# A change to a kernel

A Trainium2 kernel in raw Bass. Each change is traced through the code before it is run; then its result is given, and at the end why.

## The inputs

From the reference program:

~~~python
kernel_name = 'mk_decoder_postln_d1_seqx_r8_0e14db'
~~~

The reference program's inputs, by name, type and shape:

~~~text
x: float32 [32, 56, 128]
ctx_1024: float32 [32, 1500, 128]
L0_attn_w_attn: float32 [128, 384]
L0_attn_b_attn: float32 [384]
L0_attn_w_proj: float32 [128, 128]
L0_attn_b_proj: float32 [128]
L0_xattn_wq: float32 [128, 128]
L0_xattn_wk: float32 [128, 128]
L0_xattn_wv: float32 [128, 128]
L0_xattn_wo: float32 [128, 128]
L0_xattn_rel_bias: float32 [32, 16]
L0_ffn_w1_w: float32 [512, 128]
L0_ffn_w1_s: float32 [512]
L0_ffn_w2_w: float32 [512, 128]
L0_ffn_w2_s: float32 [512]
L0_ffn_h1_w: float32 [512, 512]
L0_ffn_h1_s: float32 [512]
L0_ffn_h2_w: float32 [512, 512]
L0_ffn_h2_s: float32 [512]
L0_ffn_w3_w: float32 [128, 512]
L0_ffn_w3_s: float32 [128]
~~~

## The kernel

This version passes the check below. Parts that the changes do not touch are left out, as marked.

~~~python
from contextlib import ExitStack
import numpy as np
import concourse.bass as bass
from concourse import mybir
F32 = mybir.dt.float32
BF16 = mybir.dt.bfloat16
ALU = mybir.AluOpType
ACT = mybir.ActivationFunctionType
AX = mybir.AxisListType
B, T, C, S = 32, 56, 128, 1500
H, DH = 16, 8
HID = 512
P = 128
EPS = 1e-5
TOK = B * T
GB = 8
NG = B // GB
GT = GB * T
TT = 2 * T
NTG = GT // TT
PAIRS = H // 2
SLOTS = 6
KRUNS = (3, 2, 1)
QPART = (0, 0, 0, 1, 1, 2)
ROWS = 2 * SLOTS * DH
C_ROW = ROWS
M_ROW = ROWS + 3
AUG = ROWS + 6
HT = H * T
HALF = HT // 2
ST = -(-S // P)
CH = 500
NCH = S // CH
RING = 3
BODY = 6
TRIPS = 4
NEAR = 146
URANGE = NEAR + T - 1
VG = 6
A_COLS, B_COLS = 3 * T, 2 * T
PIECES = 5
MASKED = -10000000000.0
LOWEST = -3.0e38
def st_rows(j):
    return min(P, S - j * P)
class Shared:
    pass
def stack_k(sp, d, m, u, signal):
    r = u % RING
    for a in range(2):
        row = a * SLOTS * DH
        for parts in KRUNS:
            sp.dma_start(m.kst[row:row + parts * DH, r, :, :],
                         d["kparts"][r, a, 0:parts, :, :].rearrange("i (e p) s -> (i e) p s", e=DH)).then_inc(signal, 16)
            row += parts * DH
def stack_q(sp, d, m, n, u, signal):
    for a in range(2):
        sp.dma_start(m.qst[a * SLOTS * DH:(a + 1) * SLOTS * DH, u % RING, :, a * T:(a + 1) * T],
                     d["qslots"][a, :, :, bass.ds(n * T, T)].rearrange(
                         "i (e p) t -> (i e) p t", e=DH)).then_inc(signal, 16)
def self_attention_block(nc, d, m):
    with ExitStack() as ctx:
        sem = lambda n: ctx.enter_context(nc.semaphore("sa_" + n))
        sb = lambda n, sh, dt=F32: ctx.enter_context(nc.sbuf_tensor(n, sh, dt))
        xt = m.xh[:, 0, :]
        qt, kt, at, qrest = (m.xh[:, i, :].rearrange("p (g n) -> p g n", g=NG) for i in (1, 2, 3, 4))
        res = m.x1[:, :, :].rearrange("p (g i) c -> p g i c", g=NG)
        wqkv, wproj, wq = sb("wqkv", [C, 3 * C]), sb("wproj", [C, C]), sb("wq", [C, C])
        bqk, bv, bproj, mask = sb("bqk", [C, 2]), sb("bv", [T, C]), sb("bproj", [TT, C]), sb("mask", [T, T])
        v = sb("v", [T, NG, GB, C])
        sc = sb("sc", [T, NG, GB, T])
        x1t = qt
        pt = at[0:T, :, :]
        smx, ssum, srec = sb("smx", [T, NG, GB]), sb("ssum", [T, NG, GB]), sb("srec", [T, NG, GB])
        stats, mv = sb("stats", [TT, NG, NTG, 6]), sb("mv", [TT, NG, NTG, 2])
        sd, rstd = sb("sd", [TT, NG, NTG]), sb("rstd", [TT, NG, NTG])
        qpart = sb("qpart", [C, 3, TOK], BF16)
# ... lines 78 to 84 left out
        wk, kpart = sb("wk0", [C, C]), sb("kpart0", [C, 3, S], BF16)
        ps = ctx.enter_context(nc.psum_tensor("sa_ps", [P, 8, 512], F32))
# ... lines 87 to 95 left out
        s_wk, s_kp, s_kf, s_kr, s_kw, s_kl = (sem(n) for n in ("wk", "kp", "kf", "kr", "kw", "kl"))
        block = ctx.enter_context(nc.Block())
        K_AT, K_BANK = {0: 0, 3: 1, 5: 2}, (6, 6, 2)
        NEAR_AT = {6: 0, 7: 1}
        def schedule(stages):
            number = {"pt": 2, "x1": 4, 6: 5}
            for tau in range(NG + 5):
                yield tau, "start"
                for st in stages:
                    if 0 <= tau - number.get(st, st) < NG:
                        yield tau - number.get(st, st), st
        NLD = 16 * 9
        @block.sync
        def _(sp):
            sp.dma_start(rel[:, :], d["rel_bias"]).then_inc(s_ur, 16)
            sp.dma_start(onehot[:, :], d["onehot"]).then_inc(s_ur, 16)
            sp.dma_start(wk[:, :], d["wk"]).then_inc(s_wk, 16)
            sp.dma_start(ctxt[0], d["ctxT"][0:C, :]).then_inc(s_cx[0], 16)
            for dst, src in ((wqkv, d["w_attn"]), (bqk, d["b_qk"]), (wproj, d["w_proj"]),
                             (wq, d["wq"]), (mask, d["mask"])):
                sp.dma_start(dst[:, :], src).then_inc(s_ld, 16)
            sp.dma_start(xt, d["xT"]).then_inc(s_ld, 16)
            sp.dma_start(bv[:, :], d["b_v"].broadcast_to([T, C])).then_inc(s_ld, 16)
            sp.dma_start(bproj[:, :], d["b_proj"].broadcast_to([TT, C])).then_inc(s_ld, 16)
            sp.dma_start(m.ident[:, :], d["ident"]).then_inc(s_ld, 16)
            sp.dma_start(m.x1[:, :, :], d["x"].rearrange("(i p) c -> p i c", p=TT)).then_inc(s_xn, 16)
            sp.dma_start(far[:, :], d["rel_bias"][31:32, :]).then_inc(s_far, 16)
            sp.wait_ge(s_ue, 1)
            sp.dma_start(d["skew"], u_sb[:, :].unsqueeze(1).broadcast_to([H, T, URANGE])).then_inc(s_ud, 16)
            sp.dma_start(ctxt[1], d["ctxT"][C:2 * C, :]).then_inc(s_cx[1], 16)
            sp.wait_ge(s_mem, 2)
            sp.dma_start(m.kst[ROWS:AUG, :, :, :].rearrange("k r p (a s) -> k (r p a) s", a=2),
                         ones[:, :].unsqueeze(1).broadcast_to([AUG - ROWS, 2 * RING * PAIRS, S // 2])).then_inc(s_kz, 16)
            sp.wait_ge(s_fd, 4)
            for r in range(RING):
                sp.dma_start(m.qst[C_ROW:C_ROW + 3, r, :, :].rearrange("i p c -> i (p c)"),
                             c_parts[:, :, :]).then_inc(s_kz, 16)
            sp.wait_ge(s_ud, 16)
            skewed = d["skew"].rearrange("(p a) t u -> a p (t u)", a=2)
            for a in range(2):
                src = skewed[a][:, T - 1:T - 1 + T * (URANGE - 1)].rearrange("p (t u) -> t p u", t=T)
                sp.dma_start(m.near_nat[a * T:(a + 1) * T, :, :], src[:, :, 0:NEAR]).then_inc(s_un, 16)
            for n in range(RING):
                sp.wait_ge(s_kr, 3 * n + 3)
                if n == 0:
                    sp.dma_start(ctxt[0], d["ctxT"][2 * C:3 * C, :]).then_inc(s_cx[2], 16)
                for i in range(3):
                    sp.dma_start(d["kparts"][n, :, i, :, :], kpart[:, i, :]).then_inc(s_kw, 16)
                sp.wait_ge(s_kw, 48 * (n + 1))
                stack_k(sp, d, m, n, s_kl)
            for g in range(NG):
                sp.wait_ge(s_q3, g + 1)
                for slot, i in enumerate(QPART):
                    sp.dma_start(d["qslots"][:, slot, :, g * GT:(g + 1) * GT],
                                 qpart[:, i, g * GT:(g + 1) * GT]).then_inc(m.s_qd[g], 16)
                if g == 0:
                    sp.wait_ge(m.s_qd[0], 16 * SLOTS)
                    for n in range(RING):
                        stack_q(sp, d, m, n, n, s_ql)
            sp.wait_ge(s_ql, 32 * RING)
            sp.wait_ge(s_kz, 16 * (1 + RING))
            sp.wait_ge(s_kl, 96 * RING)
        @block.gpsimd
        def _(pool):
            nc.gpsimd.memset(m.qst[:, :, :, :], 0.0).then_inc(s_mem, 1)
            nc.gpsimd.memset(ones[:, :], 1.0).then_inc(s_mem, 1)
            nc.gpsimd.memset(eps[:, :], EPS).then_inc(s_xb, 1)
            for n in range(RING):
                pool.wait_ge(s_kf, 3 * n + 3)
                nc.gpsimd.tensor_tensor(kpart[:, 1, :], k_left, kpart[:, 0, :], ALU.subtract).then_inc(s_kr, 1)
                pool.wait_ge(s_kr, 3 * n + 1)
                nc.gpsimd.tensor_tensor(k_left, k_left, kpart[:, 0, :], ALU.subtract).then_inc(s_kr, 1)
                pool.wait_ge(s_kr, 3 * n + 2)
                nc.gpsimd.tensor_tensor(kpart[:, 2, :], k_left, kpart[:, 1, :], ALU.subtract).then_inc(s_kr, 1)
                if n == 0:
                    pool.wait_ge(s_ld, NLD)
                    pool.wait_ge(s_xn, 16)
                    nc.gpsimd.tensor_tensor(m.x1[:, :, :], m.x1[:, :, :],
                                            bproj[:, :].unsqueeze(1).broadcast_to([TT, NG * NTG, C]),
                                            ALU.add).then_inc(s_xb, 1)
                    pool.wait_ge(s_xb, 2)
            pool.wait_ge(s_kr, 3 * RING)
            nc.gpsimd.memset(m.vals[:, :, :, :], 1.0).then_inc(s_mem, 1)
# ... lines 179 to 272 left out
        def _(act):
            for g, st in schedule((5, 0, 3, 1, 4, 6)):
                if st == "start" and g in K_AT:
                    n = K_AT[g]
                    if n:
                        act.wait_ge(s_kw, 48 * n)
                        act.wait_ge(s_kr, 3 * n)
                    for c in range(NCH):
                        act.wait_ge(s_kp, 3 * n + c + 1)
                        cols, src = slice(c * CH, (c + 1) * CH), ps[:, K_BANK[n] + c % 2, 0:CH]
                        nc.scalar.copy(kpart[:, 0, cols], src)
                        nc.scalar.copy(k_left[:, cols], src).then_inc(s_kf, 1)
                if (g, st) == (0, "start"):
                    act.wait_ge(s_ld, NLD)
                if st == 0:
                    act.wait_ge(s_q, g + 1)
                    nc.scalar.activation(qt[:, g, :], ps[:, 0, 0:GT], ACT.Identity, bias=bqk[:, 0:1]).then_inc(s_qe, 1)
                if st == 1:
                    act.wait_ge(s_sub, g + 1)
                    nc.scalar.activation(sc[:, g, :, :], sc[:, g, :, :], ACT.Exp).then_inc(s_e, 1)
                if st == 3:
                    act.wait_ge(s_o, g + 1)
                    nc.scalar.copy(at[:, g, :], ps[:, 6, 0:GT]).then_inc(s_oe, 1)
                if st == 4:
                    act.wait_ge(s_var, g + 1)
                    act.wait_ge(s_xb, 1)
                    nc.scalar.activation(sd[:, g, :], mv[:, g, :, 1], ACT.Sqrt, bias=eps[:, 0:1]).then_inc(s_sd, 1)
                if st == 5:
                    act.wait_ge(s_x1t, g + 1)
                    nc.scalar.copy(x1t[:, g, :], ps[:, 1, 0:GT]).then_inc(s_x1e, 1)
                if st == 6:
                    act.wait_ge(s_qx, g + 1)
                    nc.scalar.copy(qpart[:, 0, g * GT:(g + 1) * GT], ps[:, 0, 0:GT]).then_inc(s_q1, 1)
        @block.vector
        def _(dve):
            count = [0]
            def link(ins):
                count[0] += 1
                ins.then_inc(s_ch, 1)
                dve.wait_ge(s_ch, count[0])
# ... lines 313 to 315 left out
            for g, st in schedule((2, 0, 1, "pt", 4, 6, "x1")):
# ... lines 317 to 354 left out
                if st == 2:
                    dve.wait_ge(s_e, g + 1)
                    link(nc.vector.tensor_reduce(ssum[:, g, :], scg, AX.X, ALU.add))
                    link(nc.vector.reciprocal(srec[:, g, :], ssum[:, g, :]))
                    nc.vector.tensor_tensor(scg, scg, bc(srec), ALU.mult).then_inc(s_p, 1)
                if st == "pt":
                    dve.wait_ge(s_pt, g + 1)
                    nc.vector.tensor_copy(pt[:, g, :], ps[0:T, 5, 0:GT]).then_inc(s_pte, 1)
                if st == 4:
                    dve.wait_ge(s_y, g + 1)
                    dve.wait_ge(s_xb, 2)
                    nc.vector.tensor_tensor(res[:, g, :, :].rearrange("p i c -> p (i c)"), ps[0:TT, 7, :],
                                            res[:, g, :, :].rearrange("p i c -> p (i c)"),
                                            ALU.add).then_inc(s_ye, 1)
                    dve.wait_ge(s_ye, g + 1)
                    for i in range(NTG):
# ... lines 371 to 382 left out
                if st == 6:
                    q = lambda i: qpart[:, i, g * GT:(g + 1) * GT]
                    dve.wait_ge(s_q1, g + 1)
                    nc.vector.tensor_tensor(qrest[:, g, :], ps[:, 0, 0:GT], q(0), ALU.subtract).then_inc(s_qr, 1)
                    dve.wait_ge(s_qr, g + 1)
                    link(nc.vector.tensor_copy(q(1), qrest[:, g, :]))
                    nc.vector.tensor_tensor(q(2), qrest[:, g, :], q(1), ALU.subtract).then_inc(s_q3, 1)
def cross_attention_block(nc, d, m):
    with ExitStack() as ctx:
        sem = lambda n: ctx.enter_context(nc.semaphore("ca_" + n))
        sb = lambda n, sh, dt=F32: ctx.enter_context(nc.sbuf_tensor(n, sh, dt))
        wk, wv = sb("wk", [C, C]), sb("wv", [C, C])
        sel = sb("sel", [P, 2, P])
        ctxt = sb("ctxt", [C, RING, S])
        k_left, kpart = sb("k_left", [C, S]), sb("kpart", [C, 3, S], BF16)
        e_sb = sb("e_sb", [P, RING, HT])
        near_out = sb("near_out", [TT, 2, NEAR])
        cmax, nmax = sb("cmax", [TT, 2, 1 + NCH, PAIRS]), sb("nmax", [TT, PAIRS])
        nmp, nm_left = sb("nmp", [PAIRS, 3, TT], BF16), sb("nm_left", [PAIRS, TT])
        x_sb, den, rec = sb("x_sb", [P, PIECES * T]), sb("den", [P, PIECES * T]), sb("rec", [P, PIECES * T])
        max_ps = ctx.enter_context(nc.psum_tensor("max_ps", [P, 2, 512], F32))
        st_ps = ctx.enter_context(nc.psum_tensor("st_ps", [P, 2, 2, 512], F32))
        pv_ps = ctx.enter_context(nc.psum_tensor("pv_ps", [P, 512], F32))
        misc = ctx.enter_context(nc.psum_tensor("misc", [P, 512], F32))
        s_w = sem("w")
        s_ctx = [sem(f"ctx{r}") for r in range(RING)]
        s_kw, s_q = [sem(f"kw{i}") for i in range(3)], [sem(f"q{r}") for r in range(RING)]
        s_kl = [sem(f"kl{r}") for r in range(RING)]
        s_md = [sem(f"md{r}") for r in range(2)]
        s_mx, s_st, s_kp, s_vp, s_nt, s_pv, s_dn = (sem(n) for n in ("mx", "st", "kp", "vp", "nt", "pv", "dn"))
        s_k1, s_kf, s_k2, s_ve, s_ex, s_xr, s_nr, s_dr = (
            sem(n) for n in ("k1", "kf", "k2", "ve", "ex", "xr", "nr", "dr"))
        s_kr, s_k3, s_np = sem("kr"), sem("k3"), sem("np")
        s_mr, s_nb, s_nm, s_rc, s_xh = (sem(n) for n in ("mr", "nb", "nm", "rc", "xh"))
        block = ctx.enter_context(nc.Block())
        def batch(g, u):
            return BODY * g + u
        def run(iteration):
            def whole(eng):
                for b in range(FIRST, 2):
                    iteration(0, b)
                with eng.Fori(0, TRIPS) as g:
                    for k in range(BODY):
                        iteration(g, 2 + k)
                for b in range(2 + BODY * TRIPS, B + 1):
                    iteration(0, b)
            return whole
        def filled(g, n, ring, step):
            return BODY // ring * step * g + step * (n // ring + 1)
        def later(g, n):
            return not isinstance(g, int) or RING <= n < B
        def wait(eng, s, v):
            if not isinstance(v, int) or v > 0:
                eng.wait_ge(s, v)
        def live(g, n):
            return not isinstance(g, int) or 0 <= n < B
        FIRST = -2
        M0 = 6
        CHUNKS = PAIRS * NCH
        MISC = {0: ("k", 0, 3), 1: ("k", 1, 3), 2: ("k", 2, 3), 3: ("den", 0, -1),
                4: ("v", 0, 1), 5: ("v", 1, 1), 6: ("nmt", 0, 1), 7: ("v", 2, 1)}
        NM, K1, K2, REC_A, REC_B, XH = M0 - 1, 3, 6, 4, 5, 7
        def max_items(g, u, j):
            for i in range(2):
                lag, n = (1, 2 * (j + ST - M0) + i) if j < M0 else (2, 2 * (j - M0) + i)
                if live(g, u + lag):
                    yield lag, n, n // PAIRS, n % PAIRS
        def misc_user(g, u, j):
            user = MISC.get(j)
            return user if user and (later if user[0] == "k" else live)(g, u + user[2]) else None
        def misc_free(pe, g, u, j):
            for back in range(1, 4 * ST):
                uu, jj = u + (j - back) // ST, (j - back) % ST
                user = misc_user(g, uu, jj)
                if user:
# ... lines 458 to 463 left out
                    else:
                        pe.wait_ge(s_dr if kind == "den" else s_nr, n + 1)
                    return
        @block.tensor
        def _(pe):
            def scores(g, u, j):
                if j == 0:
                    pe.wait_ge(s_md[u % 2], filled(g, u, 2, 48))
                wait(pe, s_ex, batch(g, u) * ST + j - 1)
                K = st_rows(j)
                for p in range(PAIRS):
                    mm = nc.tensor.matmul(st_ps[0:K, j % 2, p // 4, (p % 4) * TT:(p % 4 + 1) * TT],
                                          m.kst[0:AUG, u % RING, p, j * P:j * P + K],
                                          m.qst[0:AUG, u % RING, p, :],
                                          start=True, stop=True)
                mm.then_inc(s_st, 1)
# ... lines 480 to 490 left out
            def values(g, u, j):
# ... lines 492 to 496 left out
                K = st_rows(j)
# ... lines 498 to 510 left out
            def iteration(g, u):
                for j in range(ST):
                    if live(g, u):
                        scores(g, u, j)
                    chunks = list(max_items(g, u, j))
                    if chunks:
                        max_chunk(g, u, chunks[0])
                    pv = (g, u - 1, ST - 2 + j) if j < 2 else (g, u, j - 2)
                    if live(g, pv[1]):
                        values(*pv)
                    if chunks:
                        max_chunk(g, u, chunks[1])
                    user = misc_user(g, u, j)
                    if not user:
                        continue
                    kind, part, lag = user
                    if isinstance(g, int) and u == -1:
                        pe.wait_ge(s_w, 16 * 4)
                    misc_free(pe, g, u, j)
                    n, r = batch(g, u + lag), (u + lag) % RING
                    if kind in ("k", "v") and part == 0:
                        pe.wait_ge(s_ctx[r], filled(g, u + lag, RING, 16))
                    if kind == "k":
                        nc.tensor.matmul(misc[:, 0:CH], wk[:, :], ctxt[:, r, part * CH:(part + 1) * CH],
                                         start=True, stop=True).then_inc(s_kp, 1)
                    if kind == "v":
                        for i in range(4):
                            t = 4 * part + i
                            mm = nc.tensor.matmul(misc[0:st_rows(t), i * C:(i + 1) * C],
                                                  ctxt[:, r, t * P:t * P + st_rows(t)], wv[:, :],
                                                  start=True, stop=True)
                        mm.then_inc(s_vp, 1)
                    if kind == "den":
                        pe.wait_ge(s_xr, n + 1)
                        nc.tensor.matmul(misc[:, 0:A_COLS], sel[:, 0, :], x_sb[:, 0:A_COLS], start=True, stop=True)
                        nc.tensor.matmul(misc[:, A_COLS:A_COLS + B_COLS], sel[:, 1, :],
                                         x_sb[:, A_COLS:A_COLS + B_COLS], start=True, stop=True).then_inc(s_dn, 1)
                    if kind == "nmt":
                        pe.wait_ge(s_nm, n + 1)
                        nc.tensor.transpose(misc[0:PAIRS, 0:TT], nmax[:, :], m.ident[0:TT, 0:TT]).then_inc(s_nt, 1)
            run(iteration)(pe)
        @block.vector
        def _(dve):
            def iteration(g, u):
                b = batch(g, u)
                for j in range(ST):
                    if j < 2 and live(g, u):
                        dve.wait_ge(s_st, b * ST + j + 1)
                        if j == 0:
                            t, near = st_ps[:, 0, :, 0:HALF], m.near_t0[:, :].rearrange("p (a c) -> p a c", a=2)
                        else:
                            t = st_ps[0:NEAR - P, 1, :, 0:HALF].rearrange("p a (h t) -> p a h t", t=T)
                            t = t[:, :, :, T - NEAR + P:T]
                            near = m.near_t1[:, :].rearrange("p (a h t) -> p a h t", a=2, t=T)
                            near = near[:, :, :, T - NEAR + P:T]
                        nc.vector.tensor_tensor(t, t, near, ALU.add).then_inc(s_nb, 1)
                    for lag, n, c, p in max_items(g, u, j):
                        dve.wait_ge(s_mx, (b + lag) * CHUNKS + n + 1)
                        r = (u + lag) % 2
                        ins = nc.vector.tensor_reduce(cmax[:, r, c, p:p + 1],
                                                      max_ps[0:TT, n % 2, (NEAR if c == 0 else 0):CH],
                                                      AX.X, ALU.max)
                        if c == 0:
                            ins = nc.vector.tensor_tensor_reduce(
                                out=near_out[:, n % 2, :], in0=max_ps[0:TT, n % 2, 0:NEAR], in1=m.near_nat[:, p, :],
                                scale=1.0, scalar=LOWEST, op0=ALU.add, op1=ALU.max, accum_out=cmax[:, r, NCH, p:p + 1])
                        ins.then_inc(s_mr, 1)
                    if j == NM and live(g, u + 1):
                        dve.wait_ge(s_mr, (b + 2) * CHUNKS)
                        wait(dve, s_nt, b + 1)
                        nc.vector.tensor_reduce(nmax[:, :], cmax[:, (u + 1) % 2, :, :].rearrange("q c p -> q p c"),
                                                AX.X, ALU.max, negate=True).then_inc(s_nm, 1)
                    if live(g, u - 1):
                        if j == REC_A:
                            dve.wait_ge(s_dr, b)
                            nc.vector.reciprocal(rec[:, 0:A_COLS], den[:, 0:A_COLS]).then_inc(s_rc, 1)
                        if j == REC_B:
                            nc.vector.reciprocal(rec[:, A_COLS:A_COLS + B_COLS],
                                                 den[:, A_COLS:A_COLS + B_COLS]).then_inc(s_rc, 1)
                        if j == XH:
                            dve.wait_ge(s_rc, 2 * b)
                            nc.vector.tensor_tensor(m.xh[:, :, bass.ds((b - 1) * T, T)],
                                                    x_sb[:, :].rearrange("p (i t) -> p i t", i=PIECES),
                                                    rec[:, :].rearrange("p (i t) -> p i t", i=PIECES),
                                                    ALU.mult).then_inc(s_xh, 1)
            run(iteration)(dve)
        @block.scalar
        def _(act):
            def v_copy(n, u, c):
                act.wait_ge(s_vp, 3 * n + c + 1)
                src = misc[:, :].rearrange("p (i n) -> p i n", i=4)
                dst = m.vals[:, u % 2, 4 * c:4 * c + 4, :]
                parts = ((P, 0, 4),) if c < 2 else ((P, 0, 3), (st_rows(ST - 1), 3, 4))
                for K, a, z in parts:
                    nc.scalar.copy(dst[0:K, a:z, 0:128].rearrange("p i (g n) -> p i g n", g=4)[:, :, :, 0:24],
                                   src[0:K, a:z, 0:96].rearrange("p i (g n) -> p i g n", g=4))
                    ins = nc.scalar.copy(
                        dst[0:K, a:z, 128:192].rearrange("p i (g n) -> p i g n", g=2)[:, :, :, 0:16],
                        src[0:K, a:z, 96:128].rearrange("p i (g n) -> p i g n", g=2))
                ins.then_inc(s_ve, 1)
            def iteration(g, u):
                b = batch(g, u)
                for j in range(ST):
                    if live(g, u):
                        w = b * ST + j
                        if j < 2:
                            act.wait_ge(s_nb, 2 * b + j + 1)
                        act.wait_ge(s_st, w + 1)
                        wait(act, s_pv, w - RING + 1)
                        K = st_rows(j)
                        nc.scalar.activation(e_sb[0:K, j % RING, :].rearrange("p (a c) -> p a c", a=2),
                                             st_ps[0:K, j % 2, :, 0:HALF], ACT.Exp).then_inc(s_ex, 1)
                    if j == 1 and live(g, u - 1):
                        act.wait_ge(s_pv, b * ST)
                        wait(act, s_xh, b - 1)
                        nc.scalar.copy(x_sb[:, :], pv_ps[:, 0:PIECES * T]).then_inc(s_xr, 1)
                    user = misc_user(g, u, j)
                    if user:
                        kind, part, lag = user
                        n = batch(g, u + lag)
                        if kind == "k":
                            act.wait_ge(s_kp, 3 * (n - RING) + part + 1)
                            if part == 0:
                                wait(act, s_k3, n - RING)
                            cols = slice(part * CH, (part + 1) * CH)
                            nc.scalar.copy(k_left[:, cols], misc[:, 0:CH]).then_inc(s_kf, 1)
                        if kind == "v":
                            v_copy(n, u + lag, part)
                        if kind == "den":
                            act.wait_ge(s_dn, n + 1)
                            nc.scalar.copy(den[:, :], misc[:, 0:PIECES * T]).then_inc(s_dr, 1)
                        if kind == "nmt":
                            act.wait_ge(s_nt, n + 1)
                            if live(g, u):
                                act.wait_ge(s_md[u % 2], filled(g, u, 2, 48))
                            nc.scalar.copy(nmp[:, 0, :], misc[0:PAIRS, 0:TT])
                            nc.scalar.copy(nm_left[:, :], misc[0:PAIRS, 0:TT]).then_inc(s_nr, 1)
                    if j == K1 and later(g, u + 3):
                        act.wait_ge(s_kf, 3 * (b + 1))
                        wait(act, s_kw[0], 16 * b)
                        nc.scalar.copy(kpart[:, 0, :], k_left[:, :]).then_inc(s_k1, 1)
                    if j == K2 and later(g, u + 3):
                        act.wait_ge(s_kr, b + 1)
                        wait(act, s_kw[1], 16 * b)
                        nc.scalar.copy(kpart[:, 1, :], k_left[:, :]).then_inc(s_k2, 1)
            run(iteration)(act)
        @block.gpsimd
        def _(pool):
            def iteration(g, u):
                b = batch(g, u)
                if later(g, u + 3):
                    pool.wait_ge(s_k1, b + 1)
                    nc.gpsimd.tensor_tensor(k_left[:, :], k_left[:, :], kpart[:, 0, :],
                                            ALU.subtract).then_inc(s_kr, 1)
                if live(g, u + 1):
                    done = 3 * (b + 1)
                    pool.wait_ge(s_nr, b + 2)
                    if later(g, u + 3):
                        pool.wait_ge(s_kr, b + 1)
                    nc.gpsimd.tensor_tensor(nmp[:, 1, :], nm_left[:, :], nmp[:, 0, :],
                                            ALU.subtract).then_inc(s_np, 1)
                    pool.wait_ge(s_np, done + 1)
                    nc.gpsimd.tensor_tensor(nm_left[:, :], nm_left[:, :], nmp[:, 0, :],
                                            ALU.subtract).then_inc(s_np, 1)
                    pool.wait_ge(s_np, done + 2)
                    nc.gpsimd.tensor_tensor(nmp[:, 2, :], nm_left[:, :], nmp[:, 1, :],
                                            ALU.subtract).then_inc(s_np, 1)
                    pool.wait_ge(s_np, done + 3)
                if later(g, u + 3):
                    pool.wait_ge(s_k2, b + 1)
                    wait(pool, s_kw[2], 16 * b)
                    nc.gpsimd.tensor_tensor(kpart[:, 2, :], k_left[:, :], kpart[:, 1, :],
                                            ALU.subtract).then_inc(s_k3, 1)
                    pool.wait_ge(s_k3, b + 1)
            run(iteration)(pool)
        @block.sync
        def _(sp):
            def load_ctx(n, u):
                sp.dma_start(ctxt[:, u % RING, :], d["ctxT"][bass.ds(n * C, C), :]).then_inc(s_ctx[u % RING], 16)
            def store_k(u, i):
                sp.dma_start(d["kparts"][u % RING, :, i, :, :], kpart[:, i, :]).then_inc(s_kw[i], 16)
            def iteration(g, u):
                b = batch(g, u)
                if later(g, u + 2):
                    sp.wait_ge(s_st, b * ST)
                    stack_q(sp, d, m, b + 2, u + 2, s_q[(u + 2) % RING])
                    for i in range(3):
                        sp.wait_ge(s_kw[i], 16 * b)
                    stack_k(sp, d, m, u + 2, s_kl[(u + 2) % RING])
                if later(g, u + 3):
                    sp.wait_ge(s_k1, b + 1)
                    store_k(u + 3, 0)
                if live(g, u + 1):
                    sp.wait_ge(s_np, 3 * (b + 2))
                    for i in range(3):
                        sp.dma_start(m.qst[M_ROW + i:M_ROW + i + 1, (u + 1) % RING, :, :],
                                     nmp[:, i, :]).then_inc(s_md[(u + 1) % 2], 16)
                if live(g, u + 4):
                    if live(g, u + 1):
                        sp.wait_ge(s_vp, 3 * (b + 2))
                    load_ctx(b + 4, u + 4)
                if later(g, u + 3):
                    sp.wait_ge(s_k2, b + 1)
                    store_k(u + 3, 1)
                if later(g, u + 3):
                    sp.wait_ge(s_k3, b + 1)
                    store_k(u + 3, 2)
            for dst, src in ((wk, d["wk"]), (wv, d["wv"])):
                sp.dma_start(dst[:, :], src).then_inc(s_w, 16)
            for i in range(2):
                sp.dma_start(sel[:, i, :], d["sel"][i]).then_inc(s_w, 16)
            for n in range(2):
                load_ctx(n, n)
            for g in range(NG):
                sp.wait_ge(m.s_qd[g], 16 * SLOTS)
            sp.dma_start(m.wo[:, :, :], d["wo"]).then_inc(m.s_wo, 16)
            run(iteration)(sp)
            sp.wait_ge(s_xh, B)
def ffn_block(nc, d, m):
    KC = HID // P
    with ExitStack() as ctx:
        sem = lambda n: ctx.enter_context(nc.semaphore("ff_" + n))
        sb = lambda n, sh, dt=F32: ctx.enter_context(nc.sbuf_tensor(n, sh, dt))
        w1, w2, w3 = sb("w1", [C, HID]), sb("w2", [C, HID]), sb("w3", [P, KC, C])
        h1, h2 = sb("h1", [P, KC, HID]), sb("h2", [P, KC, HID])
        scales, s3 = sb("scales", [P, 4, KC]), sb("s3", [TT, C])
        res, x2 = sb("f_res", [TT, NG, NTG, C]), sb("x2", [TT, NG, NTG, C])
# ... lines 738 to 742 left out
        ps = ctx.enter_context(nc.psum_tensor("ff_ps", [P, 8, 512], F32))
        s_ld, s_y, s_ye, s_var, s_sd, s_x2, s_t, s_te = (sem(n) for n in ("ld", "y", "ye", "var", "sd", "x2", "t", "te"))
        s_mm, s_g, s_u, s_h1, s_h2, s_y3, s_y3e = (sem(n) for n in ("mm", "g", "u", "h1", "h2", "y3", "y3e"))
        s_out, s_o, s_ch, s_eps = (sem(n) for n in ("out", "o", "ch", "eps"))
        block = ctx.enter_context(nc.Block())
        NLD = 16 * 10
        BANKS = 6
# ... lines 750 to 753 left out
        def bank(n):
            return 2 + n % BANKS
        Y_BANK = (0, 7, 6, 5)
        def free(pe, n):
            if n < BANKS and bank(n) in Y_BANK:
                pe.wait_ge(s_ye, Y_BANK.index(bank(n)) + 1)
            if n >= BANKS:
                kind, g, o, w = items[n - BANKS]
                s = {("in", 0): s_g, ("in", 1): s_u, ("h1", 0): s_h1, ("h2", 0): s_h2}[kind, w]
                pe.wait_ge(s, g * KC + o + 1)
        @block.sync
        def _(sp):
            for dst, src in ((w1, "w1"), (w2, "w2")):
                sp.dma_start(dst[:, :], d[src]).then_inc(s_ld, 16)
            for dst, src in ((w3, "w3"), (h1, "h1"), (h2, "h2")):
                sp.dma_start(dst[:, :, :], d[src].rearrange("(k p) n -> p k n", p=P)).then_inc(s_ld, 16)
            for i in range(4):
                sp.dma_start(scales[:, i, :], d["scales"][i]).then_inc(s_ld, 16)
            sp.dma_start(s3[:, :], d["s3"].broadcast_to([TT, C])).then_inc(s_ld, 16)
            for g in range(NG):
                sp.wait_ge(s_o, g + 1)
                sp.dma_start(d["out"][g * GT:(g + 1) * GT, :].rearrange("(i p) c -> p i c", p=TT),
                             out[:, g, :, :]).then_inc(s_out, 16)
            sp.wait_ge(s_out, 16 * NG)
        @block.gpsimd
        def _(pool):
            nc.gpsimd.memset(eps[:, :], EPS).then_inc(s_eps, 1)
        @block.tensor
        def _(pe):
            def project(g):
                for i in range(NTG):
                    t0 = g * GT + i * TT
                    for k in range(PIECES):
                        mm = nc.tensor.matmul(ps[0:TT, Y_BANK[g], i * C:(i + 1) * C], m.xh[:, k, t0:t0 + TT], m.wo[:, k, :],
                                              start=(k == 0), stop=(k == PIECES - 1))
                mm.then_inc(s_y, 1)
            def transposes(g):
                pe.wait_ge(s_x2, g + 1)
                if g:
                    pe.wait_ge(s_te, g)
                for i in range(NTG):
                    mm = nc.tensor.transpose(ps[:, 1, i * TT:(i + 1) * TT], x2[:, g, i, :], m.ident[0:TT, 0:TT])
                mm.then_inc(s_t, 1)
            def product(n):
                kind, g, o, w = items[n]
                free(pe, n)
                if kind == "in":
                    pe.wait_ge(s_te, g + 1)
                    mm = nc.tensor.matmul(ps[:, bank(n), 0:GT], (w1, w2)[w][:, o * P:(o + 1) * P], x2t[:, g, :],
                                          start=True, stop=True)
                else:
                    weights, src, s = (h1, ha, s_u) if kind == "h1" else (h2, hb, s_h1)
                    pe.wait_ge(s, (g + 1) * KC)
                    for k in range(KC):
                        mm = nc.tensor.matmul(ps[:, bank(n), 0:GT], weights[:, k, o * P:(o + 1) * P], src[:, k, g, :],
                                              start=(k == 0), stop=(k == KC - 1))
                mm.then_inc(s_mm, 1)
            pe.wait_ge(m.s_wo, 16)
            for g in range(NG):
                project(g)
            transposes(0)
            pe.wait_ge(s_ld, NLD)
            for g in range(NG):
                for n in range(2 * KC * g, 2 * KC * (g + 1)):
                    product(n)
                    if n == 2 * KC * g + KC and g + 1 < NG:
                        transposes(g + 1)
            for n in range(2 * KC * NG, len(items)):
                product(n)
            for g in range(NG):
                pe.wait_ge(s_h2, (g + 1) * KC)
                if g >= 2:
                    pe.wait_ge(s_y3e, g - 1)
                for i in range(NTG):
                    for k in range(KC):
                        mm = nc.tensor.matmul(ps[0:TT, g % 2, i * C:(i + 1) * C], ha[:, k, g, i * TT:(i + 1) * TT],
                                              w3[:, k, :], start=(k == 0), stop=(k == KC - 1))
                mm.then_inc(s_y3, 1)
        @block.scalar
        def _(act):
            act.wait_ge(s_eps, 1)
            def deviation(g, last=0):
                act.wait_ge(s_var, last + g + 1)
                nc.scalar.activation(sd[:, g, :], mv[:, g, :, 1], ACT.Sqrt, bias=eps[:, 0:1]).then_inc(s_sd, 1)
            def transposed(g):
                act.wait_ge(s_t, g + 1)
                nc.scalar.copy(x2t[:, g, :], ps[:, 1, 0:GT]).then_inc(s_te, 1)
            deviation(0)
            transposed(0)
            for g in range(1, NG):
                deviation(g)
            act.wait_ge(s_ld, NLD)
            for g in range(NG):
                for o in range(KC):
                    n = number["in", g, o, 0]
                    act.wait_ge(s_mm, n + 1)
                    if g * KC + o >= 2:
                        act.wait_ge(s_u, g * KC + o - 1)
                    nc.scalar.activation(gate[:, o % 2, :], ps[:, bank(n), 0:GT], ACT.Silu,
                                         scale=scales[:, 0, o:o + 1]).then_inc(s_g, 1)
                    if o == KC // 2 and g + 1 < NG:
                        transposed(g + 1)
            for kind, row, dst, s in (("h1", 2, hb, s_h1), ("h2", 3, ha, s_h2)):
                for g in range(NG):
                    for o in range(KC):
                        n = number[kind, g, o, 0]
                        act.wait_ge(s_mm, n + 1)
                        nc.scalar.activation(dst[:, o, g, :], ps[:, bank(n), 0:GT], ACT.Gelu,
                                             scale=scales[:, row, o:o + 1]).then_inc(s, 1)
            for g in range(NG):
                deviation(g, NG)
        @block.vector
        def _(dve):
            count = [0]
            def link(ins):
                count[0] += 1
                ins.then_inc(s_ch, 1)
                dve.wait_ge(s_ch, count[0])
            def norm(g, dst, done, last=0):
                for i in range(NTG):
                    ins = nc.vector.bn_stats(stats[:, g, i, :], res[:, g, i, :])
                link(ins)
                for i in range(NTG):
                    ins = nc.vector.bn_aggr(mv[:, g, i, :], stats[:, g, i, :])
                ins.then_inc(s_var, 1)
                dve.wait_ge(s_sd, last + g + 1)
                link(nc.vector.reciprocal(rstd[:, g, :], sd[:, g, :]))
                for i in range(NTG):
                    ins = nc.vector.tensor_scalar(dst[:, g, i, :], res[:, g, i, :], mv[:, g, i, 0:1],
                                                  rstd[:, g, i:i + 1], ALU.subtract, ALU.mult)
                ins.then_inc(done, 1)
            def first(g):
                dve.wait_ge(s_y, g + 1)
                nc.vector.tensor_tensor(res[:, g, :, :].rearrange("p i c -> p (i c)"), ps[0:TT, Y_BANK[g], :],
                                        m.x1[:, g * NTG:(g + 1) * NTG, :].rearrange("p i c -> p (i c)"),
                                        ALU.add).then_inc(s_ye, 1)
                dve.wait_ge(s_ye, g + 1)
                norm(g, x2, s_x2)
            for g in range(NG):
                first(g)
            dve.wait_ge(s_ld, NLD)
            for g in range(NG):
                for o in range(KC):
                    n = number["in", g, o, 1]
                    dve.wait_ge(s_mm, n + 1)
                    dve.wait_ge(s_g, g * KC + o + 1)
                    nc.vector.scalar_tensor_tensor(out=ha[:, o, g, :], in0=ps[:, bank(n), 0:GT],
                                                   scalar=scales[:, 1, o:o + 1], in1=gate[:, o % 2, :],
                                                   op0=ALU.mult, op1=ALU.mult).then_inc(s_u, 1)
            for g in range(NG):
                dve.wait_ge(s_y3, g + 1)
                nc.vector.tensor_tensor(y3[:, g % 2, :, :], ps[0:TT, g % 2, :].rearrange("p (i c) -> p i c", i=NTG),
                                        s3[:, :].unsqueeze(1).broadcast_to([TT, NTG, C]), ALU.mult).then_inc(s_y3e, 1)
                dve.wait_ge(s_y3e, g + 1)
                link(nc.vector.tensor_tensor(res[:, g, :, :], y3[:, g % 2, :, :], x2[:, g, :, :], ALU.add))
                norm(g, out, s_o, NG)
def build(nc, d):
    with ExitStack() as ctx:
        sb = lambda n, sh, dt=F32: ctx.enter_context(nc.sbuf_tensor(n, sh, dt))
        m = Shared()
        m.s_qd = [ctx.enter_context(nc.semaphore(f"qd{g}")) for g in range(NG)]
        m.s_wo = ctx.enter_context(nc.semaphore("wo_ready"))
        m.wo = sb("wo_sb", [P, PIECES, C])
        m.ident = sb("ident_sb", [P, P])
        m.x1 = sb("x1", [TT, NG * NTG, C])
        m.xh = sb("xh", [P, PIECES, TOK])
        with ExitStack() as inner:
            ib = lambda n, sh, dt=F32: inner.enter_context(nc.sbuf_tensor(n, sh, dt))
            m.near_nat = ib("near_nat", [TT, PAIRS, NEAR])
            m.near_t0, m.near_t1 = ib("near_t0", [P, HT]), ib("near_t1", [NEAR - P, HT])
            m.kst, m.qst = ib("kst", [P, RING, PAIRS, S], BF16), ib("qst", [P, RING, PAIRS, TT], BF16)
            m.vals = ib("vals", [P, 2, ST, 32 * VG])
            self_attention_block(nc, d, m)
            cross_attention_block(nc, d, m)
        ffn_block(nc, d, m)
def _bucket_start():
    return [1, 2, 3, 4, 5, 6, 7, 8, 12, 16, 23, 32, 46, 64, 91]
def _onehot():
    starts = _bucket_start()
    out = np.zeros((32, URANGE), np.float32)
    for u in range(URANGE):
        r = u - (T - 1)
        out[(16 if r > 0 else 0) + sum(abs(r) >= x for x in starts), u] += 1.0
        out[31, u] -= 1.0
    return out
def _selectors():
    out = np.zeros((2, P, P), np.float32)
    for q in range(4):
        out[0, 32 * q + 31, 32 * q:32 * q + 32] = 1.0
        for r in (q % 2, q % 2 + 2):
            out[1, 32 * r + 31, 32 * q:32 * q + 32] = 1.0
    return out
def _by_pair(w):
    return np.asarray(w).reshape(C, PAIRS, 2, DH).transpose(0, 2, 3, 1).reshape(C, C)
def _wo_pieces(wo):
    out = np.zeros((P, PIECES, C), wo.dtype)
    rows = wo.reshape(H, DH, C)
    for q in range(4):
        for k in range(3):
            out[32 * q + 8 * k:32 * q + 8 * k + 8, k] = rows[3 * q + k]
        for k in range(2):
            out[32 * q + 8 * k:32 * q + 8 * k + 8, 3 + k] = rows[12 + 2 * (q % 2) + k]
    return out
def kernel(x, ctx_1024, L0_attn_w_attn, L0_attn_b_attn, L0_attn_w_proj, L0_attn_b_proj, L0_xattn_wq, L0_xattn_wk,
           L0_xattn_wv, L0_xattn_wo, L0_xattn_rel_bias, L0_ffn_w1_w, L0_ffn_w1_s, L0_ffn_w2_w, L0_ffn_w2_s,
           L0_ffn_h1_w, L0_ffn_h1_s, L0_ffn_h2_w, L0_ffn_h2_s, L0_ffn_w3_w, L0_ffn_w3_s):
    import concourse.bacc as _bacc
    from concourse.bass_utils import run_bass_kernel_spmd as _run
    x, ctx = np.asarray(x), np.asarray(ctx_1024)
    flat = x.reshape(TOK, C)
    b_attn = np.asarray(L0_attn_b_attn)
    arrays = {
        "x": flat, "xT": flat.T, "ctxT": ctx.transpose(0, 2, 1).reshape(B * C, S),
        "w_attn": L0_attn_w_attn, "b_qk": b_attn[0:2 * C].reshape(2, C).T, "b_v": b_attn[2 * C:].reshape(1, C),
        "w_proj": L0_attn_w_proj, "b_proj": np.asarray(L0_attn_b_proj).reshape(1, C),
        "mask": np.where(np.tril(np.ones((T, T), bool)), 0.0, MASKED).astype(np.float32),
        "wq": _by_pair(L0_xattn_wq), "wk": _by_pair(L0_xattn_wk), "wv": L0_xattn_wv, "wo": _wo_pieces(np.asarray(L0_xattn_wo)),
        "rel_bias": L0_xattn_rel_bias, "onehot": _onehot(), "ident": np.eye(P, dtype=np.float32),
        "sel": _selectors(),
        "w1": np.asarray(L0_ffn_w1_w).T, "w2": np.asarray(L0_ffn_w2_w).T, "h1": np.asarray(L0_ffn_h1_w).T,
        "h2": np.asarray(L0_ffn_h2_w).T, "w3": np.asarray(L0_ffn_w3_w).T,
        "scales": np.stack([np.asarray(a).reshape(HID // P, P).T
                            for a in (L0_ffn_w1_s, L0_ffn_w2_s, L0_ffn_h1_s, L0_ffn_h2_s)]),
        "s3": np.asarray(L0_ffn_w3_s).reshape(1, C),
    }
    nc = _bacc.Bacc("TRN2", target_bir_lowering=False, num_devices=1)
    ins, d = {}, {}
    for name, a in arrays.items():
        a = np.ascontiguousarray(a)
        ins[f"in_{name}"] = a
        d[name] = nc.dram_tensor(f"in_{name}", a.shape, mybir.dt.from_np(a.dtype), kind="ExternalInput").ap()
    d["out"] = nc.dram_tensor("out", (TOK, C), F32, kind="ExternalOutput").ap()
    d["skew"] = nc.dram_tensor("skew", (H, T, URANGE), F32, kind="Internal").ap()
    d["qslots"] = nc.dram_tensor("qslots", (2, SLOTS, C // 2, TOK), BF16, kind="Internal").ap()
    d["kparts"] = nc.dram_tensor("kparts", (RING, 2, 3, C // 2, S), BF16, kind="Internal").ap()
    build(nc, d)
    r = _run(nc, [ins], core_ids=[0])
    return np.asarray(r.results[0]["out"]).reshape(B, T, C)
~~~

## The check

Each version is built for the chip and then run in the instruction-level simulator with its race detector on. The run must end, and the outputs must be finite and agree with the reference within bounds. A version can fail by a data race, a semaphore race, a deadlock, NaN or inf, wrong values, a read of memory that it has not written, or a refusal by the build. The simulator fills memory that was never written with NaN and refuses most reads of bytes that still belong to an earlier tile.

## Change 1, to the kernel above

~~~diff
--- before.py
+++ after.py
@@ -63,7 +63,8 @@
         sem = lambda n: ctx.enter_context(nc.semaphore("sa_" + n))
         sb = lambda n, sh, dt=F32: ctx.enter_context(nc.sbuf_tensor(n, sh, dt))
         xt = m.xh[:, 0, :]
-        qt, kt, at, qrest = (m.xh[:, i, :].rearrange("p (g n) -> p g n", g=NG) for i in (1, 2, 3, 4))
+        qt = m.xh[:, 1, :].rearrange("p (g n) -> p g n", g=NG)
+        kt, at, qrest = (sb(n, [C, NG, GT]) for n in ("kt", "at", "qrest"))
         res = m.x1[:, :, :].rearrange("p (g i) c -> p g i c", g=NG)
         wqkv, wproj, wq = sb("wqkv", [C, 3 * C]), sb("wproj", [C, C]), sb("wq", [C, C])
         bqk, bv, bproj, mask = sb("bqk", [C, 2]), sb("bv", [T, C]), sb("bproj", [TT, C]), sb("mask", [T, T])
@@ -400,11 +401,12 @@
         cmax, nmax = sb("cmax", [TT, 2, 1 + NCH, PAIRS]), sb("nmax", [TT, PAIRS])
         nmp, nm_left = sb("nmp", [PAIRS, 3, TT], BF16), sb("nm_left", [PAIRS, TT])
         x_sb, den, rec = sb("x_sb", [P, PIECES * T]), sb("den", [P, PIECES * T]), sb("rec", [P, PIECES * T])
+        own, x_own = sb("own", [P, PIECES]), sb("x_own", [P, PIECES * T])
         max_ps = ctx.enter_context(nc.psum_tensor("max_ps", [P, 2, 512], F32))
         st_ps = ctx.enter_context(nc.psum_tensor("st_ps", [P, 2, 2, 512], F32))
         pv_ps = ctx.enter_context(nc.psum_tensor("pv_ps", [P, 512], F32))
         misc = ctx.enter_context(nc.psum_tensor("misc", [P, 512], F32))
-        s_w = sem("w")
+        s_w, s_own = sem("w"), sem("own")
         s_ctx = [sem(f"ctx{r}") for r in range(RING)]
         s_kw, s_q = [sem(f"kw{i}") for i in range(3)], [sem(f"q{r}") for r in range(RING)]
         s_kl = [sem(f"kl{r}") for r in range(RING)]
@@ -412,8 +414,8 @@
         s_mx, s_st, s_kp, s_vp, s_nt, s_pv, s_dn = (sem(n) for n in ("mx", "st", "kp", "vp", "nt", "pv", "dn"))
         s_k1, s_kf, s_k2, s_ve, s_ex, s_xr, s_nr, s_dr = (
             sem(n) for n in ("k1", "kf", "k2", "ve", "ex", "xr", "nr", "dr"))
-        s_kr, s_k3, s_np = sem("kr"), sem("k3"), sem("np")
-        s_mr, s_nb, s_nm, s_rc, s_xh = (sem(n) for n in ("mr", "nb", "nm", "rc", "xh"))
+        s_kr, s_k3, s_np, s_ro = sem("kr"), sem("k3"), sem("np"), sem("ro")
+        s_mr, s_nb, s_nm, s_rc, s_xo, s_xh = (sem(n) for n in ("mr", "nb", "nm", "rc", "xo", "xh"))
         block = ctx.enter_context(nc.Block())
         def batch(g, u):
             return BODY * g + u
@@ -588,11 +590,14 @@
                             nc.vector.reciprocal(rec[:, A_COLS:A_COLS + B_COLS],
                                                  den[:, A_COLS:A_COLS + B_COLS]).then_inc(s_rc, 1)
                         if j == XH:
-                            dve.wait_ge(s_rc, 2 * b)
-                            nc.vector.tensor_tensor(m.xh[:, :, bass.ds((b - 1) * T, T)],
-                                                    x_sb[:, :].rearrange("p (i t) -> p i t", i=PIECES),
-                                                    rec[:, :].rearrange("p (i t) -> p i t", i=PIECES),
-                                                    ALU.mult).then_inc(s_xh, 1)
+                            dve.wait_ge(s_ro, b)
+                            nc.vector.tensor_tensor(x_own[:, :], x_sb[:, :], rec[:, :], ALU.mult).then_inc(s_xo, 1)
+                        if j == XH + 1:
+                            dve.wait_ge(s_xo, b)
+                            for i, (lo, hi) in enumerate(((0, A_COLS), (A_COLS, A_COLS + B_COLS))):
+                                nc.vector.tensor_reduce(m.xh[:, i, bass.ds((b - 1) * T, T)],
+                                                        x_own[:, lo:hi].rearrange("p (i t) -> p t i", t=T),
+                                                        AX.X, ALU.add).then_inc(s_xh, 1)
             run(iteration)(dve)
         @block.scalar
         def _(act):
@@ -622,7 +627,7 @@
                                              st_ps[0:K, j % 2, :, 0:HALF], ACT.Exp).then_inc(s_ex, 1)
                     if j == 1 and live(g, u - 1):
                         act.wait_ge(s_pv, b * ST)
-                        wait(act, s_xh, b - 1)
+                        wait(act, s_xo, b - 1)
                         nc.scalar.copy(x_sb[:, :], pv_ps[:, 0:PIECES * T]).then_inc(s_xr, 1)
                     user = misc_user(g, u, j)
                     if user:
@@ -656,12 +661,20 @@
             run(iteration)(act)
         @block.gpsimd
         def _(pool):
+            pool.wait_ge(s_own, 16)
             def iteration(g, u):
                 b = batch(g, u)
                 if later(g, u + 3):
                     pool.wait_ge(s_k1, b + 1)
                     nc.gpsimd.tensor_tensor(k_left[:, :], k_left[:, :], kpart[:, 0, :],
                                             ALU.subtract).then_inc(s_kr, 1)
+                if live(g, u - 1):
+                    pool.wait_ge(s_rc, 2 * b)
+                    nc.gpsimd.tensor_tensor(rec[:, :].rearrange("p (i t) -> p i t", t=T),
+                                            rec[:, :].rearrange("p (i t) -> p i t", t=T),
+                                            own[:, :].unsqueeze(2).broadcast_to([P, PIECES, T]),
+                                            ALU.mult).then_inc(s_ro, 1)
+                    pool.wait_ge(s_ro, b)
                 if live(g, u + 1):
                     done = 3 * (b + 1)
                     pool.wait_ge(s_nr, b + 2)
@@ -724,8 +737,9 @@
             for g in range(NG):
                 sp.wait_ge(m.s_qd[g], 16 * SLOTS)
             sp.dma_start(m.wo[:, :, :], d["wo"]).then_inc(m.s_wo, 16)
+            sp.dma_start(own[:, :], d["own"]).then_inc(s_own, 16)
             run(iteration)(sp)
-            sp.wait_ge(s_xh, B)
+            sp.wait_ge(s_xh, 2 * B)
 def ffn_block(nc, d, m):
     KC = HID // P
     with ExitStack() as ctx:
@@ -783,9 +797,9 @@
             def project(g):
                 for i in range(NTG):
                     t0 = g * GT + i * TT
-                    for k in range(PIECES):
-                        mm = nc.tensor.matmul(ps[0:TT, Y_BANK[g], i * C:(i + 1) * C], m.xh[:, k, t0:t0 + TT], m.wo[:, k, :],
-                                              start=(k == 0), stop=(k == PIECES - 1))
+                    for k in range(2):
+                        mm = nc.tensor.matmul(ps[0:TT, Y_BANK[g], i * C:(i + 1) * C], m.xh[:, k, t0:t0 + TT],
+                                              m.wo[:, k, :], start=(k == 0), stop=(k == 1))
                 mm.then_inc(s_y, 1)
             def transposes(g):
                 pe.wait_ge(s_x2, g + 1)
@@ -913,10 +927,10 @@
         m = Shared()
         m.s_qd = [ctx.enter_context(nc.semaphore(f"qd{g}")) for g in range(NG)]
         m.s_wo = ctx.enter_context(nc.semaphore("wo_ready"))
-        m.wo = sb("wo_sb", [P, PIECES, C])
+        m.wo = sb("wo_sb", [P, 2, C])
         m.ident = sb("ident_sb", [P, P])
         m.x1 = sb("x1", [TT, NG * NTG, C])
-        m.xh = sb("xh", [P, PIECES, TOK])
+        m.xh = sb("xh", [P, 2, TOK])
         with ExitStack() as inner:
             ib = lambda n, sh, dt=F32: inner.enter_context(nc.sbuf_tensor(n, sh, dt))
             m.near_nat = ib("near_nat", [TT, PAIRS, NEAR])
@@ -945,14 +959,20 @@
     return out
 def _by_pair(w):
     return np.asarray(w).reshape(C, PAIRS, 2, DH).transpose(0, 2, 3, 1).reshape(C, C)
-def _wo_pieces(wo):
-    out = np.zeros((P, PIECES, C), wo.dtype)
+def _wo_rows(wo):
+    out = np.zeros((P, 2, C), wo.dtype)
     rows = wo.reshape(H, DH, C)
     for q in range(4):
         for k in range(3):
-            out[32 * q + 8 * k:32 * q + 8 * k + 8, k] = rows[3 * q + k]
+            out[32 * q + 8 * k:32 * q + 8 * k + 8, 0] = rows[3 * q + k]
         for k in range(2):
-            out[32 * q + 8 * k:32 * q + 8 * k + 8, 3 + k] = rows[12 + 2 * (q % 2) + k]
+            out[32 * q + 8 * k:32 * q + 8 * k + 8, 1] = rows[12 + 2 * (q % 2) + k]
+    return out
+def _own():
+    out = np.zeros((P, PIECES), np.float32)
+    for row in range(P):
+        for i in range(PIECES):
+            out[row, i] = row % 32 // 8 == (i if i < 3 else i - 3)
     return out
 def kernel(x, ctx_1024, L0_attn_w_attn, L0_attn_b_attn, L0_attn_w_proj, L0_attn_b_proj, L0_xattn_wq, L0_xattn_wk,
            L0_xattn_wv, L0_xattn_wo, L0_xattn_rel_bias, L0_ffn_w1_w, L0_ffn_w1_s, L0_ffn_w2_w, L0_ffn_w2_s,
@@ -967,9 +987,9 @@
         "w_attn": L0_attn_w_attn, "b_qk": b_attn[0:2 * C].reshape(2, C).T, "b_v": b_attn[2 * C:].reshape(1, C),
         "w_proj": L0_attn_w_proj, "b_proj": np.asarray(L0_attn_b_proj).reshape(1, C),
         "mask": np.where(np.tril(np.ones((T, T), bool)), 0.0, MASKED).astype(np.float32),
-        "wq": _by_pair(L0_xattn_wq), "wk": _by_pair(L0_xattn_wk), "wv": L0_xattn_wv, "wo": _wo_pieces(np.asarray(L0_xattn_wo)),
+        "wq": _by_pair(L0_xattn_wq), "wk": _by_pair(L0_xattn_wk), "wv": L0_xattn_wv, "wo": _wo_rows(np.asarray(L0_xattn_wo)),
         "rel_bias": L0_xattn_rel_bias, "onehot": _onehot(), "ident": np.eye(P, dtype=np.float32),
-        "sel": _selectors(),
+        "sel": _selectors(), "own": _own(),
         "w1": np.asarray(L0_ffn_w1_w).T, "w2": np.asarray(L0_ffn_w2_w).T, "h1": np.asarray(L0_ffn_h1_w).T,
         "h2": np.asarray(L0_ffn_h2_w).T, "w3": np.asarray(L0_ffn_w3_w).T,
         "scales": np.stack([np.asarray(a).reshape(HID // P, P).T
~~~

### Trace

1. The diff, hunk by hunk.
- Self-attention: `kt, at, qrest` become their own tensors `[C, NG, GT]`; `qt` stays in `m.xh[:, 1, :]`, `xt` in `m.xh[:, 0, :]`.
- Cross tensors: `own` [P,5] and `x_own` [P,280] are added, with semaphores `s_own`, `s_ro`, `s_xo`.
- DVE: at j=7 the product goes to `x_own`; at j=8 two reduces write `m.xh[:, i, ...]`, giving two `s_xh` increments per batch.
- ACT: the `x_sb` copy waits on `s_xo`.
- Pool: waits on `s_own`, then multiplies `rec` by `own` in each iteration.
- SP: loads `own`; its last wait is `2 * B`.
- FFN: `project` uses 2 pieces; `wo` and `xh` shrink to 2 pieces.
- Host: `_wo_rows` and `_own`.

2. Space and shapes. Each new self-attention tensor is 4·448·4 = 7168 bytes per partition, 21504 for three. `xh` loses 3·1792·4 = 21504 and `wo` loses 3·512 = 1536. Self-attention therefore shrinks by 1536, and the cross block shrinks by far more than the 1140 it adds. `pt = at[0:T, :, :]` still has shape [T, 4, 448]. The printed users `at[:, g, :]`, `qrest[:, g, :]` and `pt[:, g, :]` index it legally. Lines 317 to 354 are left out and not judged.

3. Does the moved layout expose an unfinished DMA? Self-attention ends with waits on `s_ql`, `s_kz`, `s_kl`, so the `qslots` stores of groups 1 to 3 may still be reading `qpart`. The cross block reuses that region, and `qpart` has moved up by 21504. With tensors placed in order from a common base, `qpart` used to begin near 2560+8+512+512+224+16384+7168+384+384+128+128 = 28392; now it covers 49896 to 60648.
 Cross offsets: `ctxt` 2048 to 20048, `k_left` to 26048, `kpart` to 35048, `e_sb` to 45800, `near_out` to 46968, `cmax` to 47224, `nmax` to 47256, `nmp` to 47928, `nm_left` to 48376, `x_sb` to 49496, `den` to 50616, `rec` to 51736, `own` to 51756, `x_own` to 52876.
 So `den`, `rec`, `own` and `x_own` now overlay `qpart`. The early writers that need not wait on SP's `s_qd` loop are `wk`, `wv`, `sel`, `ctxt` slots 0 and 1, and the maxima `near_out`, `cmax`, `nmax`, then `nmp`, `nm_left`; all end by 48376, below `qpart`. Rounding to 32 bytes shifts these by under 100.

4. Are the overlaid writes ordered? `own` is loaded after `sp.wait_ge(m.s_qd[g], 16 * SLOTS)` for all g. `den`, `rec` and `x_own` are first written at u=1, after values of batch 0, after its scores, which wait on `s_md[0]`; SP starts those DMAs only in `run(iteration)(sp)`, after the same loop. The stores are complete by then. As for `kt`, `at`, `qrest`, only engine instructions are printed touching them, and those finish before the next block.

5. First trip of the new chain, u=1, b=1. DVE at j=4 passes `s_dr` ≥ 1 and writes the A part of `rec`; j=5 writes the B part, so `s_rc` = 2. Pool passes `pool.wait_ge(s_rc, 2 * b)` and multiplies, raising `s_ro` to 1. DVE at j=7 passes `s_ro` ≥ 1, writes `x_own` and raises `s_xo` to 1. At j=8, which exists because ST=12, it waits `s_xo` ≥ 1 and reduces; `s_xh` = 2. Every read follows a completion count, so the Trainium skill's VectorE warning about same-engine read-after-write is met.

6. Middle and last trips. At u=8 (g=1, k=0), b=8: `s_rc` 16, `s_ro` 8, `s_xo` 8, `s_xh` 16. At u=32 only `live(g, u - 1)` holds: `s_rc` 64, `s_ro` 32, `s_xo` 32, `s_xh` 64. SP's `sp.wait_ge(s_xh, 2 * B)` asks for 64. The body covers u=2 to 25, the tail 26 to 32, without a gap. Each new semaphore has one incrementing source.

7. Could Pool's new place deadlock? In iteration u it holds back `s_np` and `s_k3` until DVE passes j=5. DVE there needs `s_nm` work from PE's chunks, `s_nt` ≥ b+1 (PE in u−1), and `s_dr` ≥ b. The last needs ACT's copies at j=0 to 3: `wait(act, s_k3, n - RING)` is `s_k3` ≥ b, Pool's trip u−1. ACT's `s_k1` copy at j=3 follows the `den` copy and needs nothing from Pool's trip u beyond this; the `s_kr` subtraction precedes the new wait, so ACT at j=6 can pass `s_kr` ≥ b+1. Pool already waited on `s_nr` ≥ b+2, which comes at j=6, later than j=5. ACT at j=1 needs `s_xo` ≥ b−1, DVE's j=7 of u−1, which needs Pool's u−1. All edges point backward. The exact waits of `max_chunk` and `misc_free` are partly left out. At start, Pool's `s_own` wait depends only on SP, which waits on nothing from Pool first.

8. Overwrites. ACT rewrites `x_sb` at u+1 after `wait(act, s_xo, b - 1)`, so the multiply has read it; the reduces no longer read `x_sb`. DVE rewrites `rec` in u+1 after `s_dr`, whose chain includes that same wait, and after `s_ro`, so both Pool and DVE have finished with it. `x_own` is rewritten at j=7 of u+1: the j=8 reads precede it on the strict FIFO engine, and DVE meanwhile waits on `s_mr` counts raised by later work of its own (or on `s_ro`, which Pool raises after waiting on such work through `s_rc`). In the tail, from u=31, no next-batch maxima remain, yet the REC_B increment that Pool waits on, and DVE waits on through `s_ro`, still follows the reduces on DVE.

9. Operand legality. Pool's `rec` and `own` are SBUF fp32, same partitions, with `own` broadcast over T; GpSimd touches no PSUM. The reduces read [P,56,3] and [P,56,2] over the free axis and write [P,56]; columns 0:168 and 168:280 cover all 280.

10. Values. Old `wo` piece k held head 3q+k at rows 32q+8k; `_own` is 1 exactly where `row % 32 // 8` equals k, and for pieces 3 and 4 equals i−3. Summing masked pieces leaves at most one nonzero term per row, in the row `_wo_rows` gives that head. Rows 24 to 31, and 16 to 31 of piece 1, meet zero weights. Masked terms are finite times 0: the passing matmul already multiplied those elements by zero weights, where a NaN or inf would have spread. `project` uses start at k=0 and stop at k=1.

11. Weighing. No fault follows from the printed lines. The riskiest new access is the write of `own`, `den`, `rec` and `x_own` over the moved `qpart`, closed by SP's `s_qd` waits ahead of the `own` load and the iterations. A pass is forecast, with residual doubt in the left-out lines and exact placement.

Verdict before the run: it passes the check (chance of passing: 86 in 100).

### Result

The version passed the check.

## Why change 1 passed

A near version failed with a data race:

~~~text
RaceCondition: Single-core race (core 0)
WRITE(own) without proper synchronization with prior op READ(qpart) that updates qd2 to 48, but this WRITE only waited on qd2 >= 0. Both are SDMA packets (numbered per (queue, engine) ring, over the whole run, in the order their producers registered them): prior is packets on HWDGE queue of SP (qSPDynamicHW) engines 0,1 (#71 on engine 0); current is packets on HWDGE queue of SP (qSPDynamicHW) engines 0,1,2,3,4,5,6,7,8,9,10,11,12,13,14,15 (#85 on engine 0): the two DMAs spray these bytes over their engines differently (or the simulator does not know which engine moves which byte of one of them, [cut]
[cut]
~~~

From that version to this one:

~~~diff
--- before.py
+++ after.py
@@ -733,5 +733,4 @@
             for i in range(2):
                 sp.dma_start(sel[:, i, :], d["sel"][i]).then_inc(s_w, 16)
-            sp.dma_start(own[:, :], d["own"]).then_inc(s_own, 16)
             for n in range(2):
                 load_ctx(n, n)
@@ -739,4 +738,5 @@
                 sp.wait_ge(m.s_qd[g], 16 * SLOTS)
             sp.dma_start(m.wo[:, :, :], d["wo"]).then_inc(m.s_wo, 16)
+            sp.dma_start(own[:, :], d["own"]).then_inc(s_own, 16)
             run(iteration)(sp)
             sp.wait_ge(s_xh, 2 * B)
~~~

The riskiest place is the load of `own`. Making `kt`, `at` and `qrest` tensors of their own pushes `qpart` 21504 bytes later in the self-attention scope, so the reused cross-attention region puts `own` on top of it. By the trace's byte sums, ignoring rounding, `own` covers 51736 to 51756. Group 2 of part 0 of `qpart` covers 51688 to 52584.

The self-attention block ends with waits on `s_ql`, `s_kz` and `s_kl`. The only `m.s_qd` wait printed there is for group 0, so stores from `qpart` can still be in flight.

What keeps it right is `sp.wait_ge(m.s_qd[g], 16 * SLOTS)` for every g, ahead of the `own` load. `den`, `rec` and `x_own` are first written behind that loop too, through `s_md`.

The near version issued the load before the loop. Its message names WRITE(own) against READ(qpart) "that updates qd2 to 48", having waited on "qd2 >= 0". 48 is group 2's third slot, the last with `QPART` 0.

The deciding rule is from the Trainium skill: nothing orders DMAs across the 16 engines until the full completion count arrives. The message agrees: the prior read ran on engines 0 and 1 and the write on engines 0 to 15, so the two spread these bytes over the engines differently. A run on a chip: not run.

The trace in hindsight. The forecast was right. Steps 3 and 4 decided it: they found the overlay of `own`, `den`, `rec` and `x_own` on the moved `qpart` and closed it with the `s_qd` loop. The near message confirms the `own` overlay, which step 3 had inferred from placement in order. Recounted: `qpart` 49896 to 60648, `own` from 51736, `s_rc` 64, `s_ro` 32, `s_xo` 32 and `s_xh` 64 at the end. A label in step 6 is false: at g=1, k=0 the code's `u` is 2 and its `b` is 8, so the numbers that step gives as u inside the loop are batch numbers; its counts stand. Step 7 rested partly on the left-out lines of `max_chunk` and `misc_free`; the pass settles in the simulator that no deadlock arises there, and that masked values stay finite as step 10 argued.

To carry over. When a change moves tensors in one scope and adds a DMA-filled tensor in a later scope that reuses the space, recompute both address ranges and check that the new load follows the full completion count of every DMA still reading the old tensor.
